# A change to a kernel

A Trainium2 kernel in Tile. Each change is traced through the code before it is run; then its result is given, and at the end why.

## The inputs

The reference program's inputs, by name, type and shape:

~~~text
L0_attn_x: float32 [2, 2048, 256]
L0_attn_lambdas: float32 [6, 1, 1, 256]
L0_attn_k_A: float32 [256, 64]
L0_attn_k_B: float32 [64, 256]
L0_attn_g_A: float32 [256, 128]
L0_attn_g_B: float32 [128, 256]
L0_attn_w_A: float32 [256, 64]
L0_attn_w_B: float32 [64, 256]
L0_attn_w_miu: float32 [1, 1, 256]
L0_attn_a_A: float32 [256, 64]
L0_attn_a_B: float32 [64, 256]
L0_attn_a_time: float32 [1, 1, 256]
L0_attn_x_A: float32 [256, 192]
L0_attn_x_B: float32 [6, 32, 256]
L0_attn_x_miu: float32 [1, 1, 256]
L0_attn_x_time: float32 [4, 64]
L0_attn_gn_gamma: float32 [256]
L0_attn_gn_beta: float32 [256]
L0_attn_rW: float32 [256, 256]
L0_attn_kW: float32 [256, 256]
L0_attn_vW: float32 [256, 256]
L0_attn_oW: float32 [256, 256]
L0_ffn_wi: float32 [1024, 256]
L0_ffn_bi: float32 [1024]
L0_ffn_wo: float32 [256, 1024]
L0_ffn_bo: float32 [256]
L0_ffn_lora_A: float32 [8, 16, 256]
L0_ffn_lora_B: float32 [8, 1024, 16]
L0_ffn_gate_w: float32 [8, 256]
L0_ffn_gate_b: float32 [8]
~~~

## The kernel

This version passes the check below.

~~~python
import math
from contextlib import ExitStack
import concourse.bass as bass
import concourse.tile as tile
from concourse import mybir
from concourse.masks import make_identity
from concourse._compat import with_exitstack
F32 = mybir.dt.float32
U8 = mybir.dt.uint8
AF = mybir.ActivationFunctionType
ALU = mybir.AluOpType
AX = mybir.AxisListType
P = 128
B, T, C = 2, 2048, 256
H, HS = 4, 64
DFF, E, R = 1024, 8, 16
L = 64
SUP = 256
NK = SUP // (B * L)
NCH = SUP // L
LEVELS = [1, 2, 4, 8, 16, 32]
LMAX = LEVELS[-1]
LN_EPS = 1e-5
GN_EPS = 1e-5 * H
DW = 66
LOG_TINY = -87.3365
CV = {"lam": 0, "x_miu": 6, "w_miu": 7, "a_time": 8, "x_time": 9}
@with_exitstack
def timemix_gated_by_lora_experts(ctx: ExitStack, tc: tile.TileContext, a: dict, out: bass.AP):
    nc = tc.nc
    PS = bass.MemoryType.PSUM
    const = ctx.enter_context(tc.tile_pool(name="const", bufs=1))
    wp = ctx.enter_context(tc.tile_pool(name="weights", bufs=1))
    hold = ctx.enter_context(tc.tile_pool(name="hold", bufs=1))
    sb2 = ctx.enter_context(tc.tile_pool(name="sb2", bufs=2))
    sb1 = ctx.enter_context(tc.tile_pool(name="sb1", bufs=1))
    ps_f = ctx.enter_context(tc.tile_pool(name="ps_f", bufs=4, space=PS))
    ps_inv = ctx.enter_context(tc.tile_pool(name="ps_inv", bufs=1, space=PS))
    ps_ch = ctx.enter_context(tc.tile_pool(name="ps_ch", bufs=1, space=PS))
    def psf(name):
        return ps_f.tile([P, 512], F32, tag="f", name=name)
    def t512(tag, name, bufs=None):
        return sb2.tile([P, 2, SUP], F32, tag=tag, name=name, bufs=bufs)
    ctx.enter_context(tc.manual_schedule(engines={mybir.EngineType.PE}))
    columns = [0]
    def matmul(out, lhsT, rhs, **kw):
        n = math.prod(rhs.shape[1:])
        side_by_side = (2 if lhsT.shape[0] <= 64 else 1) * (2 if lhsT.shape[1] <= 64 else 1)
        columns[0] += max(n, lhsT.shape[1]) // side_by_side
        nc.tensor.matmul(out, lhsT, rhs, **kw)
    def transpose(out, in_):
        columns[0] += P // 2
        nc.tensor.transpose(out, in_, ident)
    xin = a["x"].rearrange("(b n k p) c -> b n p k c", b=B, k=NK, p=L)
    xout = out.rearrange("b (n k p) c -> b n p k c", k=NK, p=L)
    NBLK = B * T // SUP
    xs_t = {}
    def half(b):
        return slice(L * b, L * b + L)
    def load_x(i):
        if i < NBLK and i not in xs_t:
            t = sb2.tile([P, NK, C], F32, tag="x", name=f"x{i}", bufs=4)
            for b in range(B):
                nc.sync.dma_start(out=t[half(b)], in_=xin[b, i])
            xs_t[i] = t
    load_x(0)
    cvec = const.tile([P, 2, 10], F32, name="cvec")
    nc.sync.dma_start(out=cvec, in_=a["cvec"].rearrange("(m p) j -> p m j", p=P))
    gateb = const.tile([P, E], F32, name="gateb")
    nc.sync.dma_start(out=gateb, in_=a["gate_b"].partition_broadcast(P))
    def weight(name, rows=P):
        src = a[name]
        k, n = src.shape[0] // rows, src.shape[1]
        t = wp.tile([rows, k, n], F32, name=f"w_{name}")
        nc.sync.dma_start(out=t, in_=src.rearrange("(k p) n -> p k n", p=rows))
        return t
    xA = weight("x_A")
    xB = weight("x_B", 96)
    lgT = weight("lgT")
    wkA = weight("wkA")
    wkB = weight("wkB")
    rWT = weight("rWT")
    kWT = weight("kWT")
    wiT = weight("wiT")
    lBT = weight("lBT")
    load_x(1)
    aA = weight("a_A")
    aB = wp.tile([P, C], F32, name="w_a_B")
    for b in range(2):
        nc.sync.dma_start(out=aB[half(b)], in_=a["a_B"])
    gA = weight("g_A")
    vWT = weight("vWT")
    gB = weight("g_B")
    woT = weight("woT")
    oWT = weight("oWT")
    biT = const.tile([P, DFF // P], F32, name="biT")
    nc.sync.dma_start(out=biT, in_=a["bi"].rearrange("(k p) -> p k", p=P), allow_slow_non_contiguous=True)
    gamma = const.tile([P, C], F32, name="gamma")
    nc.sync.dma_start(out=gamma, in_=a["gn_gamma"].partition_broadcast(P))
    beta = const.tile([P, C], F32, name="beta")
    nc.sync.dma_start(out=beta, in_=a["gn_beta"].partition_broadcast(P))
    bo2 = const.tile([P, C], F32, name="bo2")
    nc.sync.dma_start(out=bo2, in_=a["bo"].partition_broadcast(P))
    nc.vector.tensor_scalar(bo2, bo2, 2.0, None, ALU.mult)
    ident = const.tile([P, P], F32, name="ident")
    make_identity(nc, ident)
    eye = const.tile([P, L], F32, name="eye")
    for b in range(B):
        nc.vector.tensor_copy(eye[half(b)], ident[half(b), half(b)])
    ones = const.tile([P, P], F32, name="ones")
    nc.gpsimd.memset(ones, 1.0)
    lower = const.tile([P, E, E], F32, name="lower")
    nc.gpsimd.memset(lower, 1.0)
    nc.gpsimd.affine_select(out=lower, in_=lower, compare_op=ALU.is_gt, fill=0.0, base=0,
                            pattern=[[1, E], [-1, E]], channel_multiplier=0)
    mask = const.tile([P, len(LEVELS), LMAX], U8, name="mask")
    maskT = const.tile([P, len(LEVELS), LMAX], U8, name="maskT")
    def constants():
        yield "F"
        for t in STbuf:
            nc.gpsimd.memset(t, 0.0)
        for t in Dbuf + M1buf:
            nc.vector.memset(t, 0.0)
            yield "F"
        for m, second in ((mask, 0), (maskT, 1)):
            mf = hold.tile([P, len(LEVELS) * LMAX], F32, name=f"mf{second}")
            nc.gpsimd.memset(mf, 1.0)
            for li, h in enumerate(LEVELS):
                n, lo = LMAX // h, second * h
                for b in range(B):
                    mv = mf[half(b), li * LMAX : (li + 1) * LMAX].rearrange("p (n h) -> p n h", h=h)
                    nc.gpsimd.affine_select(out=mv, in_=mv, compare_op=ALU.is_ge, fill=0.0, base=-lo,
                                            pattern=[[-2 * h, n], [0, h]], channel_multiplier=1)
                    nc.gpsimd.affine_select(out=mv, in_=mv, compare_op=ALU.is_ge, fill=0.0, base=lo + h - 1,
                                            pattern=[[2 * h, n], [0, h]], channel_multiplier=-1)
                if li % 2:
                    yield "F"
            nc.vector.tensor_copy(m, mf.rearrange("p (l c) -> p l c", c=LMAX))
        yield None
    def mask_of(m, li, h, k):
        n = LMAX // h
        v = m[:, li, :].rearrange("p (n h) -> p n h", h=h)
        return v.unsqueeze(1).broadcast_to([P, k, n, h])
    def runs(ap, h, which):
        d = len(ap.shape)
        if d == 2:
            return ap.rearrange("p (n w h) -> p n w h", w=2, h=h)[:, :, which, :]
        return ap.rearrange("p m (n w h) -> p m n w h", w=2, h=h)[:, :, :, which, :]
    xtsel = const.tile([P, 2, H], F32, name="xtsel")
    nc.gpsimd.memset(xtsel, 0.0)
    for c in range(2):
        for par in range(2):
            rows = slice(64 * par, 64 * par + 64)
            nc.vector.tensor_copy(xtsel[rows, c, 2 * c + par : 2 * c + par + 1],
                                  cvec[rows, c, CV["x_time"] : CV["x_time"] + 1])
    def cv(name, c, j=0):
        k = CV[name] + j
        return cvec[:, c, k : k + 1]
    Dbuf = [hold.tile([P, 2, 8 * NK, DW], F32, name=f"D{j}") for j in range(2)]
    M1buf = [hold.tile([P, NK * H, L], F32, name=f"M1_{j}") for j in range(2)]
    STbuf = [hold.tile([P, 2, B, L], F32, name=f"ST_{j}") for j in range(2)]
    first = hold.tile([P, 2, NCH, L], F32, name="first")
    nc.gpsimd.memset(first, 0.0)
    xT_last = [first]
    data = {}
    state = [0]
    count = {"M1": 0}
    def take(bufs, kind):
        count[kind] += 1
        return bufs[count[kind] % len(bufs)]
    def normed(i):
        q = data[i] = {}
        load_x(i + 1)
        xt = q["x"] = xs_t.pop(i)
        st = sb1.tile([P, NK, 6], F32, tag="bst", name=f"bst{i}")
        mv = sb1.tile([P, NK, 2], F32, tag="bmv", name=f"bmv{i}")
        for k in range(NK):
            nc.vector.bn_stats(st[:, k, :], xt[:, k, :])
            nc.vector.bn_aggr(mv[:, k, :], st[:, k, :])
        rstd = sb1.tile([P, NK], F32, tag="rstd", name=f"rstd{i}")
        nc.vector.tensor_scalar(rstd, mv[:, :, 1], LN_EPS, None, ALU.add)
        nc.scalar.activation(rstd, rstd, AF.Sqrt)
        nc.vector.reciprocal(rstd, rstd)
        xn = q["xn"] = sb1.tile([P, 2, SUP], F32, tag="xn", name=f"xn{i}")
        for k in range(NK):
            nc.vector.tensor_scalar(xn[:, k, :], xt[:, k, :], mv[:, k, 0:1], rstd[:, k : k + 1],
                                    ALU.subtract, ALU.mult)
    def turned(i):
        q = data[i]
        xTp = psf(f"xTp{i}").rearrange("p (c t) -> p c t", c=2)
        for c in range(2):
            for k in range(NK):
                transpose(xTp[:, c, k * P : (k + 1) * P], q["xn"][:, k, c * P : (c + 1) * P])
        xT = q["xT"] = sb2.tile([P, 2, SUP], F32, tag="xT", name=f"xT{i}", bufs=3)
        nc.scalar.copy(xT, xTp)
        dx = q["dx"] = sb1.tile([P, 2, SUP], F32, tag="dx", name=f"dx{i}")
        xj = xT.rearrange("p c (j t) -> p c j t", t=L)
        dj = dx.rearrange("p c (j t) -> p c j t", t=L)
        xm_, dm = xT.rearrange("p c (j t) -> p (c j) t", t=L), dx.rearrange("p c (j t) -> p (c j) t", t=L)
        nc.gpsimd.tensor_sub(dm[:, :, 1:], xm_[:, :, 0 : L - 1], xm_[:, :, 1:])
        nc.gpsimd.tensor_sub(dj[:, :, B:, 0:1], xj[:, :, 0 : NCH - B, L - 1 : L], xj[:, :, B:, 0:1])
        before = xT_last[0]
        nc.gpsimd.tensor_sub(dj[:, :, 0:B, 0:1], before[:, :, NCH - B :, L - 1 : L], xj[:, :, 0:B, 0:1])
        xT_last[0] = xj
        xm = q["xm"] = sb1.tile([P, 2, SUP], F32, tag="xm", name=f"xm{i}")
        for c in range(2):
            nc.vector.scalar_tensor_tensor(xm[:, c, :], dx[:, c, :], cv("x_miu", c), xT[:, c, :],
                                           ALU.mult, ALU.add)
    def front(i):
        yield "F"
        if i == 0:
            normed(0)
            turned(0)
        q = data[i]
        xT, xm, dx = q["xT"], q["xm"], q["dx"]
        lgp = psf(f"lgp{i}")[:, : NK * (P + E)].rearrange("p (k r) -> p k r", k=NK)
        for k in range(NK):
            for c in range(2):
                matmul(lgp[:, k, :], xT[:, c, k * P : (k + 1) * P], lgT[:, c, :], start=(c == 0), stop=(c == 1))
        lg = sb1.tile([P, NK, E], F32, tag="lg", name=f"lg{i}")
        nc.vector.tensor_tensor(lg, lgp[:, :, P:], gateb.unsqueeze(1).broadcast_to([P, NK, E]), ALU.add)
        low = q["low"] = sb2.tile([P, NK, P], F32, tag="low", name=f"low{i}")
        nc.scalar.copy(low, lgp[:, :, 0:P])
        yield "F"
        mixp = psf(f"mixp{i}").rearrange("p (m t) -> p m t", m=2)
        for m in range(2):
            for c in range(2):
                matmul(mixp[:96, m, :], xA[:, c, m * 96 : (m + 1) * 96], xm[:, c, :],
                       start=(c == 0), stop=(c == 1))
        mix = sb1.tile([96, 2, SUP], F32, tag="mix", name=f"mix{i}")
        nc.scalar.activation(mix, mixp[:96], AF.Tanh)
        mx = sb1.tile([P, NK], F32, tag="mx", name=f"mx{i}")
        nc.vector.tensor_reduce(mx, lg, AX.X, ALU.max)
        for k in range(NK):
            nc.vector.tensor_scalar(lg[:, k, :], lg[:, k, :], mx[:, k : k + 1], LOG_TINY,
                                    ALU.subtract, ALU.max)
        ex = sb1.tile([P, NK, E], F32, tag="ex", name=f"ex{i}")
        nc.scalar.activation(ex, lg, AF.Exp)
        gt = sb1.tile([P, NK, E, E], F32, tag="gt", name=f"gt{i}")
        ge = sb1.tile([P, NK, E, E], F32, tag="ge", name=f"ge{i}")
        other = lg.unsqueeze(2).broadcast_to([P, NK, E, E])
        own = lg.unsqueeze(3).broadcast_to([P, NK, E, E])
        nc.vector.tensor_tensor(gt, other, own, ALU.is_gt)
        nc.vector.tensor_tensor(ge, other, own, ALU.is_ge)
        nc.vector.tensor_tensor(ge, ge, lower.unsqueeze(1).broadcast_to([P, NK, E, E]), ALU.mult)
        nc.vector.tensor_tensor(gt, gt, ge, ALU.max)
        rank = sb1.tile([P, NK, E], F32, tag="rank", name=f"rank{i}")
        nc.vector.tensor_reduce(rank, gt, AX.X, ALU.add)
        oh = q["oh"] = sb2.tile([P, NK, 2, E], F32, tag="oh", name=f"oh{i}")
        for s in range(2):
            nc.vector.tensor_scalar(oh[:, :, s, :], rank, float(s), None, ALU.is_equal)
        den = sb1.tile([P, NK], F32, tag="den", name=f"den{i}")
        nc.vector.tensor_reduce(den, ex, AX.X, ALU.add)
        nc.vector.reciprocal(den, den)
        nc.vector.scalar_tensor_tensor(ex, rank, 2.0, ex, ALU.is_lt, ALU.mult)
        vsum = q["vsum"] = sb2.tile([P, NK], F32, tag="vsum", name=f"vsum{i}")
        nc.vector.tensor_reduce(vsum, ex, AX.X, ALU.add)
        nc.vector.tensor_tensor(vsum, vsum, den, ALU.mult)
        def mixed(*groups):
            mp = [psf(f"miu{i}_{g}").rearrange("p (c t) -> p c t", c=2) for g in groups]
            for c in range(2):
                for g, p in zip(groups, mp):
                    r0, m = 32 * (g % 3), g // 3
                    matmul(p[:, c, :], xB[r0 : r0 + 32, m, c * P : (c + 1) * P], mix[r0 : r0 + 32, m, :],
                           start=True, stop=True)
            xds = []
            for g, p in zip(groups, mp):
                xd = t512("ta", f"xd{i}_{g}", 6)
                for c in range(2):
                    nc.vector.scalar_tensor_tensor(xd[:, c, :], p[:, c, :], cv("lam", c, g), dx[:, c, :],
                                                   ALU.add, ALU.mult)
                nc.gpsimd.tensor_add(xd, xd, xT)
                xds.append(xd)
            return xds
        def project(w, src, name):
            p = psf(name).rearrange("p (c t) -> p c t", c=2)
            for co in range(2):
                for c in range(2):
                    matmul(p[:, co, :], w[:, c, co * P : (co + 1) * P], src[:, c, :],
                           start=(c == 0), stop=(c == 1))
            return p
        AR = q["AR"] = sb2.tile([P, 2, 516], F32, tag="AR", name=f"AR{i}", bufs=3)
        BK = q["BK"] = sb2.tile([P, 2, 2 * SUP], F32, tag="BK", name=f"BK{i}", bufs=3)
        rv = AR[:, 1, 1:513].rearrange("p (c t) -> p c t", c=2)
        av = AR[:, 0, 0:512].rearrange("p (c t) -> p c t", c=2)
        bv = BK[:, 0, :].rearrange("p (c t) -> p c t", c=2)
        kv = BK[:, 1, :].rearrange("p (c t) -> p c t", c=2)
        yield "M"
        xw, xk = mixed(1, 2)
        yield "M"
        xr, xa = mixed(0, 4)
        yield "F"
        wkp = psf(f"wkp{i}")[:, :SUP]
        for c in range(2):
            for j, src in ((0, xw), (1, xk)):
                matmul(wkp[half(j), :], wkA[:, c, half(j)], src[:, c, :], start=(c == 0), stop=(c == 1))
        wk = sb1.tile([P, SUP], F32, tag="wk", name=f"wk{i}")
        nc.scalar.activation(wk, wkp, AF.Tanh)
        aap = psf(f"aap{i}")[:, :P]
        for c in range(2):
            for j in range(2):
                matmul(aap[half(j), :], aA[:, c, :], xa[:, c, j * P : (j + 1) * P], start=(c == 0), stop=(c == 1))
        aa = sb1.tile([P, P], F32, tag="aa", name=f"aa{i}")
        nc.scalar.copy(aa, aap)
        yield "F"
        nc.scalar.copy(rv, project(rWT, xr, f"rp{i}"))
        yield "F"
        kp = ps_ch.tile([P, 2, 512], F32, tag="ch", name=f"kp{i}")
        for co in range(2):
            for c in range(2):
                matmul(kp[:, co, 0:SUP], kWT[:, c, co * P : (co + 1) * P], xk[:, c, :], start=(c == 0), stop=False)
        zp = psf(f"zp{i}").rearrange("p (c t) -> p c t", c=2)
        for co in range(2):
            for dst, j in ((zp[:, co, :], 0), (kp[:, co, 0:SUP], 1)):
                matmul(dst, wkB[half(j), 0, co * P : (co + 1) * P], wk[half(j), :], start=(j == 0), stop=True)
        agp = [psf(f"agp{i}")[:, 0 : 2 * P].rearrange("p (c t) -> p c t", c=2), kp[:, :, SUP : SUP + P]]
        for co in range(2):
            for j in range(2):
                matmul(agp[j][:, co, :], aB[half(j), co * P : (co + 1) * P], aa[half(j), :], start=True, stop=True)
        kp = kp[:, :, 0:SUP]
        kraw = sb1.tile([P, 2, SUP], F32, tag="kraw", name=f"kraw{i}")
        nc.scalar.copy(kraw, kp)
        ksq = sb1.tile([P, 2, SUP], F32, tag="ksq", name=f"ksq{i}")
        nc.scalar.activation(ksq, kp, AF.Square)
        dec = q["dec"] = sb2.tile([P, 2 * SUP], F32, tag="dec", name=f"dec{i}")
        dec3 = dec.rearrange("p (c t) -> p c t", c=2)
        for co in range(2):
            nc.scalar.activation(dec3[:, co, :], zp[:, co, :], AF.Sigmoid, bias=cv("w_miu", co))
        ag = sb1.tile([P, 2, SUP], F32, tag="ag", name=f"ag{i}")
        for co in range(2):
            for j in range(2):
                nc.scalar.activation(ag[:, co, j * P : (j + 1) * P], agp[j][:, co, :], AF.Sigmoid,
                                     bias=cv("a_time", co))
        nc.gpsimd.tensor_add(ksq[:, 0, :], ksq[:, 0, :], ksq[:, 1, :])
        nc.vector.tensor_scalar(dec, dec, 2.0**-114, math.exp(-0.5), ALU.max, ALU.mult)
        yield "M"
        xg, xv = mixed(5, 3)
        yield "F"
        ssp = psf(f"ssp{i}")[:, :SUP]
        matmul(ssp, ones, ksq[:, 0, :], start=True, stop=True)
        rn = sb1.tile([P, SUP], F32, tag="rn", name=f"rn{i}")
        nc.vector.tensor_scalar(rn, ssp, 1e-24, None, ALU.max)
        nc.vector.reciprocal(rn, rn)
        yield "F"
        ggp = psf(f"ggp{i}")[:, :SUP]
        for c in range(2):
            matmul(ggp, gA[:, c, :], xg[:, c, :], start=(c == 0), stop=(c == 1))
        gg = q["gg"] = sb2.tile([P, SUP], F32, tag="gg", name=f"gg{i}", bufs=3)
        nc.scalar.activation(gg, ggp, AF.Tanh)
        nc.scalar.activation(rn, rn, AF.Sqrt)
        sq = t512("ta", f"sq{i}", 6)
        nc.scalar.activation(sq, dec3, AF.Sqrt)
        kn = t512("ta", f"kn{i}", 6)
        nc.gpsimd.tensor_mul(kn, kraw, rn.unsqueeze(1).broadcast_to([P, 2, SUP]))
        nc.scalar.mul(av, kn, -1.0)
        nc.vector.scalar_tensor_tensor(bv, ag, 2.0, kn, ALU.mult, ALU.mult)
        nc.gpsimd.tensor_mul(kv, kn, sq)
        yield "F"
        vp = psf(f"vp{i}").rearrange("p (k c) -> p k c", k=NK)
        for k in range(NK):
            for c in range(2):
                matmul(vp[:, k, :], xv[:, c, k * P : (k + 1) * P], vWT[:, c, :],
                       start=(c == 0), stop=(c == 1))
        V = q["V"] = sb2.tile([P, NK, C], F32, tag="V", name=f"V{i}", bufs=3)
        nc.scalar.copy(V, vp)
        rk = t512("ta", f"rk{i}", 6)
        nc.gpsimd.tensor_mul(rk, kn, rv)
        if i + 1 < NBLK:
            normed(i + 1)
            yield "F"
            turned(i + 1)
        yield "F"
        bop = psf(f"bop{i}")[:, : NK * H].rearrange("p (k h) -> p k h", h=H)
        for k in range(NK):
            for c in range(2):
                matmul(bop[:, k, :], rk[:, c, k * P : (k + 1) * P], xtsel[:, c, :],
                       start=(c == 0), stop=(c == 1))
        bon = q["bon"] = sb2.tile([P, NK * H], F32, tag="bon", name=f"bon{i}", bufs=3)
        nc.vector.tensor_copy(bon, bop.rearrange("p k h -> p (k h)"))
        yield None
    def levels(i):
        q = data[i]
        AR, BK = q["AR"], q["BK"]
        D = q["D"] = Dbuf[i % 2]
        X = sb1.tile([P, NK * H, L], F32, tag="X", name=f"X{i}")
        Z = q["Z"] = sb2.tile([P, NK * H, L], F32, tag="Z", name=f"Z{i}")
        def blocks():
            for k in range(NK):
                for pair in range(2):
                    for b in range(B):
                        for par in range(2):
                            yield k, pair, b, par, half(par), ((pair * NK + k) * B + b) * L
        def products(li, h):
            levp = [psf(f"lev{i}_{h}_{par}").rearrange("p (m q n h) -> p m q n h", m=4 * NK, q=2, h=h)
                    for par in range(2)]
            for key in range(2):
                for k, pair, b, par, rows, c0 in blocks():
                    matmul(levp[par][half(b), (k * 2 + pair) * 2 + key], BK[rows, key, c0 : c0 + L],
                           runs(AR[rows, :, c0 : c0 + L], h, 1), start=True, stop=True)
            for par in range(2):
                nc.vector.copy_predicated(
                    runs(D[:, par, :, 0:L], h, 1), mask_of(mask, li, h, 8 * NK),
                    levp[par].rearrange("p m q n h -> p (m q) n h"))
        def last_queries():
            lp = [psf(f"last{i}_{par}")[:, 0 : 4 * NK].unsqueeze(2) for par in range(2)]
            for key in range(2):
                for k, pair, b, par, rows, c0 in blocks():
                    matmul(lp[par][half(b), (k * 2 + pair) * 2 + key, :], BK[rows, key, c0 : c0 + L],
                           AR[rows, 1, c0 + L : c0 + L + 1], start=True, stop=True)
            for par in range(2):
                nc.vector.tensor_copy(
                    D[:, par].rearrange("p (m q) v -> p m q v", q=2)[:, :, 1, L : L + 1], lp[par])
        def decay_on(h):
            np_ = SUP // h
            bpv = q["bp"].rearrange("p (n w) -> p n w", w=2)
            first = bpv[:, :, 0:1].unsqueeze(1).broadcast_to([P, 2, np_, h])
            second = bpv[:, :, 1:2].unsqueeze(1).broadcast_to([P, 2, np_, h])
            ka = runs(BK, h, 0)
            nc.gpsimd.tensor_mul(ka, ka, second)
            qa = runs(AR[:, :, 0 : 2 * SUP], h, 1)
            nc.vector.tensor_tensor(qa, qa, first, ALU.mult)
            nbp = sb2.tile([P, np_], F32, tag=f"bp{2 * h}", name=f"bp{i}_{2 * h}", bufs=3 if h == LMAX else 1)
            nc.gpsimd.tensor_mul(nbp, bpv[:, :, 0], bpv[:, :, 1])
            q["bp"] = nbp
        def each():
            for e in range(H):
                for k in range(NK):
                    for b in range(B):
                        yield e, k, b, k * H + e
        def inv_tile(name):
            t = ps_inv.tile([P, NK, 512], F32, tag="inv", name=name).rearrange("p k (e v) -> p (k e) v", e=H)
            return t[:, :, 0:LMAX], t[:, :, LMAX : LMAX + L]
        def by_run(t, h):
            return t.rearrange("p m (n h) -> p m n h", h=h)
        def first_inverse():
            nt = ps_inv.tile([P, 2, 512], F32, tag="inv", name=f"n{i}")[:, :, 0 : NK * 2 * LMAX]
            nt = nt.rearrange("p z (m n) -> p z m n", n=LMAX)
            for k, pair, b, par, rows, c0 in blocks():
                matmul(nt[half(b), par, k * 2 + pair, :], AR[rows, 0, c0 : c0 + L],
                       runs(BK[rows, 0, c0 : c0 + L], 1, 0).squeeze(2), start=True, stop=True)
            for par in range(2):
                xv = X.rearrange("p (m z) (n w) -> p z m n w", z=2, w=2)[:, par, :, :, 0]
                nc.vector.copy_predicated(xv, maskT[:, 0, :].unsqueeze(1).broadcast_to([P, NK * 2, LMAX]),
                                          nt[:, par])
        def transposed(zt):
            for e, k, b, m in each():
                matmul(zt[half(b ^ k), m], X[half(b), m, :], eye[half(b)], start=True, stop=True)
        def inverse1(li, h, m1):
            m1 = by_run(m1, h)
            for e, k, b, m in each():
                matmul(m1[half(b ^ k), m], D[half(b), e % 2, (k * 2 + e // 2) * 4, 0:L],
                       runs(X[half(b), m, :], h, 0), start=True, stop=True)
        def inverse2(li, h, xp):
            xp, M1 = by_run(xp, h), q["M1"]
            for e, k, b, m in each():
                matmul(xp[half(b), m], Z[half(b ^ k), m, :], runs(M1[half(b ^ k), m, :], h, 0),
                       start=True, stop=True)
            nc.vector.copy_predicated(runs(X, h, 0), mask_of(maskT, li, h, NK * H), xp)
        def last_inverse(li, h, zp):
            zp, M1 = by_run(zp, h), q["M1"]
            for e, k, b, m in each():
                matmul(zp[half(b), m], M1[half(b), m, :], runs(Z[half(b), m, :], h, 1),
                       start=True, stop=True)
            nc.vector.copy_predicated(runs(Z, h, 1), mask_of(mask, li, h, NK * H), zp)
        q["bp"] = q["dec"]
        nc.gpsimd.tensor_copy(X, eye.unsqueeze(1).broadcast_to([P, NK * H, L]))
        yield "T"
        products(0, 1)
        first_inverse()
        decay_on(1)
        yield "T"
        products(1, 2)
        decay_on(2)
        zt = inv_tile(f"zt{i}_1")[1]
        transposed(zt)
        nc.scalar.copy(Z, zt)
        for li, h in list(enumerate(LEVELS))[1:]:
            yield "T"
            m1, zt = inv_tile(f"m1p{i}_{h}")
            inverse1(li, h, m1)
            if h > 2:
                transposed(zt)
            M1 = q["M1"] = take(M1buf, "M1")
            nc.scalar.copy(runs(M1, h, 0), by_run(m1, h))
            if h > 2:
                nc.scalar.copy(Z, zt)
            yield "T"
            if h < LMAX:
                products(li + 1, 2 * h)
                decay_on(2 * h)
                inverse2(li, h, inv_tile(f"x{i}_{h}")[0])
            else:
                last_queries()
                lastr = AR[:, 1, 1:513].rearrange("p (m t) -> p m t", t=L)[:, :, L - 1 : L]
                nc.vector.tensor_tensor(lastr, lastr, q["bp"].unsqueeze(2), ALU.mult)
                last_inverse(li, h, inv_tile(f"z{i}_{h}")[0])
        yield None
    def chunks(i):
        q = data[i]
        AR, BK, V, xt = q["AR"], q["BK"], q["V"], q["x"]
        D, Z = q["D"], q["Z"]
        bpk = q["bp"].rearrange("p (a k b) -> p a k b", a=2, k=NK)
        Y = sb1.tile([P, NK, C], F32, tag="Y", name=f"Y{i}")
        YS = t512("tc", f"YS{i}")
        BT = [None] * NK
        def of_head(ap, e):
            return ap[:, e * L : (e + 1) * L]
        def pair_matrix(k, b, par, pair, key, query):
            return D[half(b), par, ((k * 2 + pair) * 2 + key) * 2 + query, query : query + L]
        def ch_tile(name):
            return ps_ch.tile([P, 2, 512], F32, tag="ch", name=name)
        def by_pair(ap):
            return ap.rearrange("p z (a j) -> p z a j", a=2)
        def like(ap):
            return ap.rearrange("p (a z j) -> p z a j", a=2, z=2)
        def keys_by_token(k):
            BTp = psf(f"BTp{i}_{k}").rearrange("p (a y s) -> p a y s", a=2, y=2)
            for pair in range(2):
                c0 = (pair * NK + k) * B * L
                for key in range(2):
                    transpose(BTp[:, pair, key, :], BK[:, key, c0 : c0 + P])
            BT[k] = sb2.tile([P, 2, 2, P], F32, tag="BT", name=f"BT{i}_{k}")
            nc.scalar.copy(BT[k], BTp)
        yield "T"
        rvp = ch_tile(f"rvp{i}")[:, :, 0:C]
        for k in range(NK):
            for e in range(H):
                for b in range(B):
                    matmul(of_head(rvp[half(b ^ k), k], e), pair_matrix(k, b, e % 2, e // 2, 1, 0),
                           of_head(V[half(b), k, :], e), start=True, stop=True)
        RV = sb1.tile([P, NK, C], F32, tag="RV", name=f"RV{i}")
        nc.scalar.copy(RV, rvp)
        for k in range(NK):
            S = STbuf[state[0] % 2]
            Sn = STbuf[(state[0] + 1) % 2]
            state[0] += 1
            yield "T"
            sa = ch_tile(f"sa{i}_{k}")
            for query, flip in ((0, k), (1, 0)):
                dst = by_pair(sa[:, :, query * P : (query + 1) * P])
                for pair in range(2):
                    for b in range(B):
                        for par in range(2):
                            c0 = ((pair * NK + k) * B + b) * L + query
                            matmul(dst[half(b ^ flip), par, pair, :], AR[half(par), query, c0 : c0 + L],
                                   S[half(par), pair, b, :], start=True, stop=True)
            rhs = sb1.tile([P, C], F32, tag="rhs", name=f"rhs{i}_{k}")
            nc.vector.tensor_tensor(like(rhs), by_pair(sa[:, :, 0:P]), like(RV[:, k, :]), ALU.add)
            nc.scalar.copy(like(YS[:, k, :]), by_pair(sa[:, :, P : 2 * P]))
            yield "N"
            keys_by_token(k)
            yield "T"
            up = ch_tile(f"up{i}_{k}")[:, 0, 0:C]
            for e in range(H):
                for b in range(B):
                    matmul(of_head(up[half(b)], e), Z[half(b ^ k), k * H + e, :], of_head(rhs[half(b ^ k)], e),
                           start=True, stop=True)
            U = sb1.tile([P, C], F32, tag="U", name=f"U{i}_{k}")
            nc.scalar.copy(U, up)
            Sd = sb1.tile([P, 2, B, L], F32, tag="Sd", name=f"Sd{i}_{k}")
            nc.gpsimd.tensor_mul(Sd, S, bpk[:, :, k, :].unsqueeze(3).broadcast_to([P, 2, B, L]))
            yield "T"
            uv = ch_tile(f"uv{i}_{k}")
            sp = by_pair(uv[:, :, 0:P])
            for pair in range(2):
                for key, val in ((1, V[:, k, :]), (0, U)):
                    for par in range(2):
                        for b in range(B):
                            matmul(sp[half(par), b, pair, :], BT[k][half(b), pair, key, half(par)],
                                   of_head(val[half(b)], 2 * pair + par), start=(key == 1), stop=(key == 0))
            yp = uv[:, :, P : P + C]
            for e in range(H):
                for key, val in ((1, V[:, k, :]), (0, U)):
                    for b in range(B):
                        matmul(of_head(yp[half(b), b], e), pair_matrix(k, b, e % 2, e // 2, key, 1),
                               of_head(val[half(b)], e), start=(key == 1), stop=(key == 0))
            nc.vector.tensor_tensor(Sn.rearrange("p a b j -> p b a j"), sp, Sd.rearrange("p a b j -> p b a j"), ALU.add)
            for b in range(B):
                nc.scalar.copy(Y[half(b), k, :], yp[half(b), b])
        yield 6
        KH = NK * H
        def heads(t):
            return t.rearrange("p k (h j) -> p (k h) j", j=HS)
        def per_head(t):
            return t.unsqueeze(2).broadcast_to([P, KH, HS])
        nc.gpsimd.tensor_add(Y, Y, YS)
        gmean = sb1.tile([P, KH], F32, tag="gmean", name=f"gmean{i}")
        nc.vector.tensor_reduce(gmean, heads(Y), AX.X, ALU.add)
        nc.vector.tensor_scalar(gmean, gmean, 1.0 / HS, None, ALU.mult)
        nc.vector.tensor_tensor(heads(Y), heads(Y), per_head(gmean), ALU.subtract)
        ysq = t512("tc", f"ysq{i}")
        nc.scalar.activation(ysq, Y, AF.Square)
        yield 7
        gvar = sb1.tile([P, KH], F32, tag="gvar", name=f"gvar{i}")
        nc.vector.tensor_reduce(gvar, heads(ysq), AX.X, ALU.add)
        nc.vector.tensor_scalar(gvar, gvar, 1.0 / HS, GN_EPS, ALU.mult, ALU.add)
        nc.scalar.activation(gvar, gvar, AF.Sqrt)
        nc.vector.reciprocal(gvar, gvar)
        nc.vector.tensor_tensor(heads(Y), heads(Y), per_head(gvar), ALU.mult)
        nc.gpsimd.tensor_mul(Y, Y, gamma.unsqueeze(1).broadcast_to([P, NK, C]))
        nc.gpsimd.tensor_add(Y, Y, beta.unsqueeze(1).broadcast_to([P, NK, C]))
        bonv = t512("tc", f"bonv{i}")
        nc.gpsimd.tensor_mul(heads(bonv), heads(V), per_head(q["bon"]))
        nc.gpsimd.tensor_add(Y, Y, bonv)
        yield 8
        gp = psf(f"gp{i}").rearrange("p (k c) -> p k c", k=NK)
        for k in range(NK):
            matmul(gp[:, k, :], q["gg"][:, k * P : (k + 1) * P], gB[:, 0, :], start=True, stop=True)
        nc.vector.tensor_tensor(Y, Y, gp, ALU.mult)
        yield 9
        ygp = psf(f"ygp{i}").rearrange("p (c t) -> p c t", c=2)
        for c in range(2):
            for k in range(NK):
                transpose(ygp[:, c, k * P : (k + 1) * P], Y[:, k, c * P : (c + 1) * P])
        yg = t512("tc", f"yg{i}")
        nc.scalar.copy(yg, ygp)
        yield 10
        finish_experts(i)
        op = psf(f"op{i}").rearrange("p (k c) -> p k c", k=NK)
        for k in range(NK):
            for c in range(2):
                matmul(op[:, k, :], yg[:, c, k * P : (k + 1) * P], oWT[:, c, :],
                       start=(c == 0), stop=(c == 1))
        gate = q["gate"]
        nc.vector.tensor_tensor(gate, op, gate, ALU.mult)
        nc.gpsimd.tensor_add(xt, xt, gate)
        for b in range(B):
            nc.sync.dma_start(out=xout[b, i], in_=xt[half(b)])
        del data[i]
        yield None
    def experts(i):
        yield "F"
        q = data[i]
        xT, oh, vsum = q["xT"], q["oh"], q["vsum"]
        la = t512("tf", f"la{i}").rearrange("p k (s r) -> p k s r", s=2)
        for s in range(2):
            (nc.vector, nc.gpsimd)[s].tensor_tensor(
                la[:, :, s, :].rearrange("p k (e r) -> p k e r", r=R),
                q["low"].rearrange("p k (e r) -> p k e r", r=R),
                oh[:, :, s, :].unsqueeze(3).broadcast_to([P, NK, E, R]), ALU.mult)
        yield "F"
        latp = psf(f"latp{i}").rearrange("p (s t) -> p s t", s=2)
        for s in range(2):
            for k in range(NK):
                transpose(latp[:, s, k * P : (k + 1) * P], la[:, k, s, :])
        lat = t512("tf", f"lat{i}")
        nc.scalar.copy(lat, latp)
        yield "F"
        hT = sb1.tile([P, DFF // P, SUP], F32, tag="hT", name=f"hT{i}")
        for f in range(DFF // P):
            fc = slice(f * P, (f + 1) * P)
            basep = psf(f"basep{i}_{f}")[:, :SUP]
            for c in range(2):
                matmul(basep, wiT[:, c, fc], xT[:, c, :], start=(c == 0), stop=(c == 1))
            base = sb2.tile([P, SUP], F32, tag="base", name=f"base{i}_{f}")
            nc.scalar.activation(base, basep, AF.Identity, bias=biT[:, f : f + 1])
            yield "F"
            lop = psf(f"lop{i}_{f}").rearrange("p (s t) -> p s t", s=2)
            matmul(lop, lBT[:, 0, fc], lat, start=True, stop=True)
            hs = sb2.tile([P, 2, SUP], F32, tag="hs", name=f"hs{i}_{f}")
            nc.vector.tensor_tensor(hs, lop, base.unsqueeze(1).broadcast_to([P, 2, SUP]), ALU.add)
            nc.scalar.activation(hs, hs, AF.Relu)
            nc.gpsimd.tensor_add(hT[:, f, :], hs[:, 0, :], hs[:, 1, :])
            yield "F"
        gate = q["gate"] = t512("gate", f"gate{i}", 3)
        for k in range(NK):
            fop = psf(f"fop{i}_{k}")[:, :C]
            for f in range(DFF // P):
                matmul(fop, hT[:, f, k * P : (k + 1) * P], woT[:, f, :],
                       start=(f == 0), stop=(f == DFF // P - 1))
            nc.vector.tensor_tensor(gate[:, k, :], fop, bo2, ALU.add)
            yield "F"
        sg = t512("tf", f"sg{i}")
        for k in range(NK):
            nc.scalar.activation(sg[:, k, :], gate[:, k, :], AF.Sigmoid, scale=vsum[:, k : k + 1])
            nc.vector.scalar_tensor_tensor(gate[:, k, :], gate[:, k, :], vsum[:, k : k + 1], sg[:, k, :],
                                           ALU.mult, ALU.mult)
        yield None
    class Part:
        def __init__(self, gen, total):
            self.gen, self.total, self.done = gen, total, 0
            self.kind = next(gen)
        def step(self):
            before = columns[0]
            self.kind = next(self.gen)
            self.done += columns[0] - before
        def live(self):
            return self.kind is not None
        def progress(self):
            return self.done / self.total
    FRONT, EXPERTS, OTHER, TURNS = 8992, 12544, 2304, 12
    ex = [0, None]
    def experts_at():
        return ex[0] + (min(ex[1].progress(), 0.999) if ex[1] else 0.0)
    def experts_step():
        if ex[1] is None:
            ex[1] = Part(experts(ex[0]), EXPERTS)
        ex[1].step()
        if not ex[1].live():
            ex[:] = ex[0] + 1, None
    def experts_ready():
        return ex[0] < NBLK and "vsum" in data.get(ex[0], {})
    def finish_experts(i):
        while ex[0] <= i:
            experts_step()
    def experts_due(w, frac):
        if w < 0:
            return 0.8 * max(0.0, (frac - 0.3) / 0.7)
        return min(NBLK, 0.8 + 0.92 * (w + frac) if w < NBLK else 0.8 + 0.92 * NBLK + frac)
    for w in range(-1, NBLK + 1):
        lv = Part(levels(w), 1) if 0 <= w < NBLK else None
        ch = Part(chunks(w - 1), OTHER) if 0 <= w - 1 else None
        fr = Part(front(w + 1), FRONT) if w + 1 < NBLK else None
        co = Part(constants(), 1) if w < 0 else None
        start = experts_due(w, 0.0)
        share = max(experts_due(w, 1.0) - start, 1e-6)
        total = (FRONT if fr else 0) + share * EXPERTS + (OTHER if ch else 0)
        spent = 0
        for j in range(TURNS):
            for p in (lv, ch):
                if p and p.kind == "T":
                    p.step()
            before = columns[0]
            if fr and fr.kind == "M":
                fr.step()
            while ch and (ch.kind == "N" or isinstance(ch.kind, int) and ch.kind <= j):
                ch.step()
            if co and co.live():
                co.step()
            end, frac = total * (j + 1) / TURNS, (j + 1) / TURNS
            while spent + columns[0] - before < end or j == TURNS - 1:
                ahead = []
                if fr and (fr.kind == "F" or fr.kind == "M" and j == TURNS - 1):
                    ahead.append((fr.progress(), 0, fr.step))
                if experts_ready() and (experts_at() < experts_due(w, frac) - 1e-3 or ahead and j < TURNS - 1):
                    ahead.append(((experts_at() - start) / share, 1, experts_step))
                if not ahead:
                    break
                min(ahead, key=lambda a: a[:2])[2]()
            spent += columns[0] - before
        while ch and ch.live():
            ch.step()
        while co and co.live():
            co.step()
        assert not any(p and p.live() for p in (lv, ch, fr, co))
def kernel(**inputs):
    import numpy as np
    import concourse.bacc as bacc
    from concourse.bass_utils import run_bass_kernel_spmd
    g = {k[3:]: np.asarray(v) for k, v in inputs.items()}
    at = {k[5:]: v for k, v in g.items() if k.startswith("attn_")}
    ff = {k[4:]: v for k, v in g.items() if k.startswith("ffn_")}
    flat = {
        "x": at["x"].reshape(B * T, C),
        "cvec": np.stack([*at["lambdas"].reshape(6, C), at["x_miu"].reshape(C), at["w_miu"].reshape(C),
                          at["a_time"].reshape(C), at["x_time"].reshape(C)], axis=1),
        "x_A": at["x_A"],
        "x_B": at["x_B"].reshape(192, C),
        "rWT": at["rW"].T, "kWT": at["kW"].T, "vWT": at["vW"].T, "oWT": at["oW"].T,
        "wkA": np.concatenate([at["w_A"], at["k_A"]], axis=1),
        "wkB": np.concatenate([at["w_B"], at["k_B"]], axis=0),
        "a_A": at["a_A"], "a_B": at["a_B"], "g_A": at["g_A"], "g_B": at["g_B"],
        "gn_gamma": at["gn_gamma"], "gn_beta": at["gn_beta"],
        "lgT": np.concatenate([ff["lora_A"].reshape(E * R, C), ff["gate_w"]], axis=0).T, "gate_b": ff["gate_b"],
        "lBT": ff["lora_B"].transpose(0, 2, 1).reshape(E * R, DFF),
        "wiT": ff["wi"].T, "bi": ff["bi"], "woT": ff["wo"].T, "bo": ff["bo"],
    }
    nc = bacc.Bacc("TRN2", target_bir_lowering=False, num_devices=1)
    arrays, args = {}, {}
    for name, v in flat.items():
        v = np.ascontiguousarray(v)
        arrays[f"in_{name}"] = v
        args[name] = nc.dram_tensor(f"in_{name}", v.shape, mybir.dt.from_np(v.dtype), kind="ExternalInput").ap()
    out = nc.dram_tensor("out_0", (B, T, C), F32, kind="ExternalOutput").ap()
    with tile.TileContext(nc) as tc:
        timemix_gated_by_lora_experts(tc, args, out)
    r = run_bass_kernel_spmd(nc, [arrays], core_ids=[0])
    return r.results[0]["out_0"]
~~~

## The check

Each version is built for the chip and then run in the instruction-level simulator with its race detector on. The run must end, and the outputs must be finite and agree with the reference within bounds. A version can fail by a data race, a semaphore race, a deadlock, NaN or inf, wrong values, a read of memory that it has not written, or a refusal by the build. The simulator fills memory that was never written with NaN and refuses most reads of bytes that still belong to an earlier tile. Tile gives a tile its slot at its first write; tiles of one tag take their slots in the order in which the code first writes them, while other ready work may be reordered; a deadlock over slots is found when the kernel is built.

## Change 1, to the kernel above

~~~diff
--- before.py
+++ after.py
@@ -41,7 +41,7 @@
         return ps_f.tile([P, 512], F32, tag="f", name=name)
     def t512(tag, name, bufs=None):
         return sb2.tile([P, 2, SUP], F32, tag=tag, name=name, bufs=bufs)
-    ctx.enter_context(tc.manual_schedule(engines={mybir.EngineType.PE}))
+    ctx.enter_context(tc.manual_schedule(engines={mybir.EngineType.PE, mybir.EngineType.DVE, mybir.EngineType.Activation, mybir.EngineType.Pool}))
     columns = [0]
     def matmul(out, lhsT, rhs, **kw):
         n = math.prod(rhs.shape[1:])
~~~

### Trace

1. One hunk. `manual_schedule(engines={PE})` becomes `{PE, DVE, Activation, Pool}`. No tile, tag, shape, index, bank or semaphore line changes. Vector, Scalar and GpSimd instructions now keep the order in which the code emits them. SP (the DMAs) stays free.

2. New condition: DVE could previously delay a write whose slot was not free and run later ready work. Now a blocked DVE write blocks everything emitted after it. So for each tag, does tile n's first write come, in emitted order, after the last access of tile n-bufs?

3. PSUM tag `f`, 4 slots. `mixed` and `products` each take two tiles and evacuate them before yielding. `lgp`, `mixp`, `wkp`, `aap`, `zp`/`agp`, `basep`, `lop` and `fop` are each read in the segment that writes them. No tile stays unread across four newer ones. Closed.

4. Tag `ch`, one slot: `kp` is read by `kraw`, `ksq` and the `ag` activations before `yield "M"`; `rvp`, `sa`, `up` and `uv` are copied in their own segments. Tag `inv`: `m1` and `zt` are views of one tile, and both are copied before the next `inv_tile`. Closed.

5. Tag `ta`, 6 slots, nine tiles per block: xw xk xr xa xg xv sq kn rk. `sq` comes after xw's last read, in `wkp`; `kn` after xk's, in `kp`; `rk` after xr's, in `rp`. Closed. `x`, 4 slots: load x(w+3) may be emitted before the store of x(w-1), but it sits on SP, which is not in the set, and its reader `normed(w+3)` comes a window later. Closed.

6. `xT`, 3 slots: xT(w+2) comes late in window w and needs experts(w-1) past its matmuls. At w=13 the experts start at 0.8+0.92*13=12.76 and pass 13 well before the window ends. Closed.

7. `vsum`, 2 slots. `vsum = q["vsum"] = sb2.tile(...)` is first written by a DVE `tensor_reduce` in front's second "F" segment. Front(w+1) runs in window w, so vsum(w+1) needs vsum(w-1) released. The last readers of vsum(w-1) are at the end of experts(w-1): the Sigmoid `scale=vsum[...]` on ACT and the DVE `scalar_tensor_tensor(gate..., vsum...)`. Does experts_at reach w before that write is emitted?

8. The schedule: `experts_due(w, 0)` is 0.8+0.92*w. w=0 gives 0.8; w=5 gives 5.4; w=10 gives 10.0; w=11 gives 10.92; w=12 gives 11.84; w=14 gives 13.68. From w=11 on the start lies below w. EXPERTS checks: 256 for transposes, 8*(512+512)=8192, 16*256=4096, total 12544, so the fraction is accurate.

9. Window 14 by hand. Start 13.68, experts(13) about two thirds done. Turn 0: front(15) progress 0 wins a tie, or follows an expert step; its first step adds 4*136=544 columns, progress 544/8992=0.06. Experts step until share progress passes 0.06, about 0.06*0.92=0.056, reaching roughly 13.74. Then front(15)'s second segment is emitted, containing the vsum(15) `tensor_reduce`. Experts(13) still owes its last hidden blocks, both `fop` sums and the `sg` tail.

10. Could experts run ahead of the due line? `or ahead and j < TURNS - 1` allows steps beyond it, but `min(ahead)` balances experts against front, so the lead is about one step, 512/12544=0.04. `finish_experts(w-1)` is called only at kind 10, so turn 10 or later. Neither closes the 0.26 gap at window 14.

11. Following it: on DVE, vsum(15)'s reduce waits for a slot. The slots hold vsum(13) and vsum(14). vsum(13)'s release needs DVE's later gate(13) operations, which in-order DVE cannot reach. vsum(14) is also read later, by experts(14). The cycle has no exit. With DVE free, the reduce could slip behind those operations, since no PE instruction reads `vsum`.

12. `low` and `oh`, also 2 slots, are read only by `la`, at the start of experts, so they close at 13.68. Operand legality and written bytes are unchanged, and same-engine data dependencies stay tracked.

13. Forecast: a slot cycle on `vsum` in the late windows (14 certainly, 11 to 13 likewise by the due line), found when the kernel is built. No value fault can come before it.

Verdict before the run: it deadlocks (chance of passing: 8 in 100).

### Result

The version deadlocked.

~~~text
DeadlockException: Deadlock detected!
Tile x14_13304 (needed by I-13305, InstDMACopy from kernel.py::64) is waiting for a slot of tag 'x' of pool 'sb2' (bufs=4); all of that tag's slots are held by x10_8893, x11_9976, x12_11173, x13_12206.
Tile vsum12_12428 (needed by I-12429, InstTensorReduce from kernel.py::257) is waiting for a slot of tag 'vsum' of pool 'sb2' (bufs=2); all of that tag's slots are held by vsum10_10264, vsum11_11351.
Tile BTp10_0_12525 (needed by I-12526, InstMatmult from kernel.py::53) is waiting for a slot of tag 'f' of pool 'ps_f' (bufs=4); all of that tag's slots are held by lev11_2_0_12433, lev11_2_1_12434, miu12_1_12511, miu12_2_12512.
If the tiles on a line above must be live at the same time, raise bufs= for their tag or give some of them another tag.
  line 775, in kernel: with tile.TileContext(nc) as tc:
~~~

## Trying a fix

Steps 7 to 11 found it. The run stops in window 11, the earliest that step 13 names: vsum12's I-12429 finds both slots held by vsum10 and vsum11. The x14 and BTp10_0 waits follow from the blocked DVE. The repair must supply a third vsum slot.

~~~diff
--- before.py
+++ after.py
@@ -254,5 +254,5 @@
         nc.vector.reciprocal(den, den)
         nc.vector.scalar_tensor_tensor(ex, rank, 2.0, ex, ALU.is_lt, ALU.mult)
-        vsum = q["vsum"] = sb2.tile([P, NK], F32, tag="vsum", name=f"vsum{i}")
+        vsum = q["vsum"] = sb2.tile([P, NK], F32, tag="vsum", name=f"vsum{i}", bufs=3)
         nc.vector.tensor_reduce(vsum, ex, AX.X, ALU.add)
         nc.vector.tensor_tensor(vsum, vsum, den, ALU.mult)
~~~

With three slots vsum(w+1) needs only vsum(w-2), whose experts are finished by window w: even window 14 starts at 13.68. low and oh close with la at the start of experts(w-1), so two slots suffice there. The new slot holds NK = 2 floats per partition, so space is a small risk. A hidden cycle on another tag remains possible, but the recount of gate, xT, ta, tc and tf finds none. Chance of passing: 90 in 100.

The patched version passed the check.

The pass confirms that a third `vsum` slot cures the cycle, and that `x` can stay at four slots, so its line was a consequence. The four ordered engines and the order in which the code emits its instructions are kept; it gives up one more `vsum` slot, which holds two floats per partition. Finishing `experts(w-1)` before `front(w+1)` writes `vsum` would be another place, not run, so a third slot was not the only repair, as "must" above had it. Other schedules are not proven, and the patched version was not run on a chip.

## Why change 1 failed

Rule, from the message and the stated slot behaviour: on an in-order engine, a tile's first write must not be emitted ahead of work that is then held behind it and that the release of the slot it needs depends on. Here that work is the last use of `vsum10` on DVE itself, emitted behind the reduce. A first write emitted before a last use that needs nothing behind it only waits. Before the change only PE was ordered, so DVE could run the ready `gate` tail ahead of the reduce. With three slots `vsum(w+1)` needs `vsum(w-2)`, which `finish_experts` guarantees in window w-1.

On a chip. The build stops while the instructions are being ordered, so no program exists and nothing reaches a chip.

The trace in hindsight. The forecast was right. Step 7 asked the deciding question, step 8 found windows from 11 on, and step 11 gave the true cycle.

Step 9 is false in "still owes its last hidden blocks, both `fop` sums": hidden blocks end at 8448/12544 = 0.673, and passing the due mark 0.68 takes the first `fop`, to 0.837, so "about two thirds done" and "reaching roughly 13.74" are wrong too. At that point only the second `fop` sum and the tail are owed. Step 10 is false in "the lead is about one step, 512/12544=0.04": a `fop` step is 2048/12544 = 0.163. Its "0.26 gap" falls with them.

Step 13 put weight on window 14, but the build stopped in window 11. There both `fop` sums of `experts(10)` had been emitted, with progress capped at 0.999, and only the tail was owed. The share 0.079/0.92 = 0.086 lay above the front's 0.06, so `front(12)` went first. Step 5 stands: the patched version passes with `x` at four slots.

To carry over. When an engine is added to `manual_schedule`, check each tag whose first write is on that engine, or is waited for by work on it. If the last use of the tile `bufs` earlier is emitted before that write, the tag is closed. If not, follow what that last use needs: there is a cycle if it leads, over any engines, to work held behind the blocked write, and no other slot of the tag can come free. Where generators interleave, count the largest step and any step that adds no progress.
